# Gated memory attention, masked cross-attention and a feed-forward layer with residuals

A Trainium2 kernel in raw Bass, and a series of changes to it. Each change is traced through the code, then its result is given.

Four of the five engine programs walk one list of steps: `prologue()` first, then `body(nt)` for `nt` equal to 1 or `KT`, chosen at run time by `short_flag`, which the vector engine computes from the mask. The `nt` = 1 plan attends only to key tile `HOT` of each batch; the `KT` plan attends to all four key tiles, one head per unit. The tensor engine writes scores, spreads and projections into PSUM banks, the scalar and vector engines evacuate them (often as a high and a low part), and the Pool engine normalises probabilities into the four-slot ring `probs`. Semaphores such as `pe["spread"]` and `dve["rcp"]` order the engines, with waits on scores computed by `score_no`. The sync and scalar queues load the inputs, each group on its own semaphore, and `stage` holds `wq`, `wo` and `w2` in turn.

## The inputs

The reference program's inputs, by name, type and shape:

~~~text
x: float32 [4, 256, 256]
ctx_1024: float32 [4, 512, 128]
mask_BxS2_bk0: bool [4, 512]
L0_xattn_W_mem: float32 [256, 128]
L0_xattn_W_gate: float32 [256, 512]
L0_xattn_b_gate: float32 [256]
L0_xattn_norm_w: float32 [256]
L1_xattn_ln_q_g: float32 [256]
L1_xattn_ln_q_b: float32 [256]
L1_xattn_Wq: float32 [256, 1024]
L1_xattn_Wkv: float32 [128, 2048]
L1_xattn_Wo: float32 [1024, 256]
L1_xattn_attn_gate: float32 [1]
L1_xattn_ln_ff_g: float32 [256]
L1_xattn_ln_ff_b: float32 [256]
L1_xattn_W1: float32 [256, 1024]
L1_xattn_W2: float32 [1024, 256]
L1_xattn_ff_gate: float32 [1]
~~~

## The kernel

This version passes the check below. Parts that the changes do not touch are left out, as marked.

~~~python
from contextlib import ExitStack
import concourse.bass as bass
from concourse import mybir
F32 = mybir.dt.float32
F32R = mybir.dt.float32r
BF16 = mybir.dt.bfloat16
U8 = mybir.dt.uint8
I32 = mybir.dt.int32
ALU = mybir.AluOpType
ACT = mybir.ActivationFunctionType
AX_X = mybir.AxisListType.X
P = 128
BANK = 512
HI, LO = 0, 1
MASKED = -(2.0 ** 100)
RMS_EPS = 1e-6
LN_EPS = 1e-5
def gated_attention_block(nc, x, ctx_in, mask, w_mem, w_gate, b_gate, norm_w, lnq_g, lnq_b, wq, wkv, wo,
                          attn_gate, lnf_g, lnf_b, w1, w2, ff_gate, out):
    B, N, D = x.shape
    M, E = ctx_in.shape[1:]
    INNER = wq.shape[1]
    FF = w1.shape[1]
    DH = 64
    H = INNER // DH
    T = N // P
    KT = M // P
    K = D // P
    PAIRS = H // 2
    FM = FF // P
    HOT = KT - 1
    assert (T, KT, K, DH * 2, D, E) == (2, 4, 2, P, 2 * P, P)
    def prologue():
        yield ("xT", 0)
        yield ("y", 0)
        yield ("ctxT", 0)
        yield ("scores", "ctx", 0, 0)
        yield ("exp", "ctx", 0, 0)
        yield ("norm", "ctx", 0, 0)
        yield ("weights",)
        for b in range(1, B):
            yield ("ctxT", b)
        yield ("spread", "ctx", 0, 0)
        yield ("k", "hot", 0)
        yield ("k", "hot", 1)
        yield ("u", 0)
        yield ("k", "hot", 2)
        yield ("k", "hot", 3)
        yield ("gate", 0)
        yield ("fuse", 0)
        yield ("rms", 0)
        yield ("k", "hot", 4)
        yield ("k", "hot", 5)
        yield ("ln1", 0)
        yield ("xT", 1)
        yield ("mask",)
        yield ("k", "hot", 6)
        yield ("k", "hot", 7)
        yield ("splitq",)
        yield ("xhat", 0)
        yield ("y", 1)
        yield ("xhT", 0)
        yield ("scores", "ctx", 1, 0)
        yield ("exp", "ctx", 1, 0)
        yield ("qbias",)
        yield ("q", 0, 0)
        yield ("norm", "ctx", 1, 0)
        for s in range(KT):
            yield ("v", "hot", s, 0)
            yield ("v", "hot", s, 1)
        yield ("splito",)
    def body(nt):
        units = 4 * nt
        def between(b, slot):
            more = b + 1 < B
            if slot == 0:
                before = [("spread", "ctx", b + 1, 0)] if more else [("x2hat", 0)]
                before.append(("q", b, 1))
                after = [("u", b + 1)] if more else [("h2T", 0, 0), ("q", b, 2)]
            elif slot == 1:
                before = [("gate", b + 1)] if more else [("q", b, 3), ("x2hat", 1)]
                after = [("fuse", b + 1), ("q", b, 2), ("rms", b + 1)] if more else [("h2T", 0, 1), ("split1",)]
            elif slot == 2:
                before = [("ln1", b + 1), ("q", b, 3)] if more else [("hbias",)]
                after = [("xhat", b + 1)] if more else []
                if b + 2 < B:
                    after += [("xT", b + 2), ("y", b + 2)]
            else:
                before = [("xhT", b + 1)] if more else []
                after = [("q", b + 1, 0)] if more else []
                if b + 2 < B:
                    after = [("scores", "ctx", b + 2, 0), ("exp", "ctx", b + 2, 0), ("norm", "ctx", b + 2, 0)] + after
            return before, after
        held = None
        owed = None
        def use():
            yield ("av", *held)
        for b in range(B):
            if nt > 1:
                if held:
                    yield ("spread", "head", *held)
                    if owed:
                        yield ("wo", *owed)
                    yield from use()
                    owed, held = (held[0], held[1] // nt), None
                for pair in range(PAIRS):
                    yield ("k", b, pair)
                for s in range(KT):
                    yield ("v", b, s, 0)
                    yield ("v", b, s, 1)
            for u in range(units):
                slot = u // nt
                before, after = between(b, slot) if u % nt == nt - 1 else ([], [])
                if held:
                    yield ("spread", "head", *held)
                yield ("scores", "head", b, u)
                yield ("exp", "head", b, u)
                projected, owed = owed, None
                if projected:
                    yield ("wo", *projected)
                yield from before
                yield ("norm", "head", b, u)
                if held:
                    yield from use()
                    if (held[1] + 1) % nt == 0:
                        owed = (held[0], held[1] // nt)
                if projected and projected[1] == 3:
                    yield ("ln2", projected[0])
                yield from after
# ... lines 130 to 155 left out
    with ExitStack() as stack:
        def sb(name, shape, dt=F32):
            return stack.enter_context(nc.sbuf_tensor(name, shape, dt))
        def sem(name):
            return stack.enter_context(nc.semaphore(name))
        def psum(name, shape):
            return stack.enter_context(nc.psum_tensor(name, shape, F32))
# ... lines 163 to 206 left out
        RING = 4
# ... lines 208 to 227 left out
        GEN, PROJ, SC, SPREAD, CONTEXT = bank[0:2], bank[2], bank[3:5], bank[5:7], bank[7]
# ... lines 229 to 250 left out
        PRO = list(prologue())
        plans = {nt: PRO + list(body(nt)) for nt in (1, KT)}
        def counts(nt):
            seen, place = {}, {}
            for st in plans[nt]:
                seen[st[0]] = seen.get(st[0], 0) + 1
                place[st] = seen[st[0]]
            return place
        class Path:
            def __init__(self, nt):
                self.nt = nt
                self.plan = plans[nt]
# ... lines 263 to 273 left out
            def bank(self, st, i=0):
                return GEN[self.use[(st, i)] % len(GEN)]
# ... lines 276 to 292 left out
            def score_no(self, kind, b, u, t):
                return T * (self.at[("scores", kind, b, u)] - 1) + t
            def last_unit(self, pair):
                return (2 * pair + 1) // self.heads
            def quads(self, b, u):
                return 4 * b + (u + 1) // self.nt
            def keys_of(self, b):
                return "hot" if self.nt == 1 else b
        paths = {nt: Path(nt) for nt in (1, KT)}
        def split_matmul(bank_ap, lhs, rhs, start, stop):
            for n, (a, c) in enumerate(((HI, HI), (HI, LO), (LO, HI))):
                last = nc.tensor.matmul(bank_ap, lhs(a), rhs(c), start=start and n == 0, stop=stop and n == 2)
            return last
        def spread_to(eng, path, st, t):
            kind, b, u = st[1:]
            if kind == "ctx":
                if b:
                    eng.wait_ge(pe["u"], b)
                return ctx_probsT[:, :, t * P:(t + 1) * P]
            unit = b * path.units + u
            if unit >= 2:
                eng.wait_ge(pe["av"], unit - 1)
            return probsT[:, unit % 2, :, t * P:(t + 1) * P]
        block = stack.enter_context(nc.Block())
        @block.sync
        def _(sp):
            def load(dst, src, s):
                sp.dma_start(dst, src).then_inc(s, 16)
            def load_x(b):
                load(x_sb[:, b * T:(b + 1) * T, :], x[b].rearrange("(t p) d -> p t d", p=P), x_in[b])
            def load_ctx(b):
                load(ctx_sb[:, b * KT:(b + 1) * KT, :], ctx_in[b].rearrange("(t p) e -> p t e", p=P), ctx_in_sem[b])
            load_x(0)
            load(wmem_sb[:, :, :], w_mem.rearrange("(p k) e -> p k e", k=K), w_in["wmem"])
            load_ctx(0)
            load(wgate_sb[:, :, :], w_gate.rearrange("(k p) f -> p k f", p=P), w_in["wgate"])
            load(bgate_row[:, :], b_gate.rearrange("(a d) -> a d", a=1), w_in["bgate"])
            for b in range(1, B):
                load_ctx(b)
            load(wkv_sb[:, :], wkv, w_in["wkv"])
            load(mask_u8[:, :], mask.rearrange("(a b) m -> a (b m)", a=1), w_in["mask"])
            load(stage[:, :].rearrange("p (k n) -> p k n", k=K), wq.rearrange("(p k) n -> p k n", k=K), w_in["wq"])
            for b in range(1, B):
                load_x(b)
            load(w1_sb[:, :, :], w1.rearrange("(p k) n -> p k n", k=K), w_in["w1"])
            sp.wait_ge(act["wsplit"], 1)
            sp.wait_ge(dve["wsplit"], 1)
            sp.wait_ge(pe["qbias"], 1)
            load(stage[:, :].rearrange("p (i n) -> p i n", n=D), wo.rearrange("(i p) n -> p i n", p=P), w_in["wo"])
            sp.wait_ge(act["wsplit"], 2)
            sp.wait_ge(pool["wsplit"], 1)
            load(stage[:, :].rearrange("p (i n) -> p i n", n=D), w2.rearrange("(i p) n -> p i n", p=P), w_in["w2"])
            for b in range(B):
                for t in range(T):
                    sp.wait_ge(dve["out"], b * T + t + 1)
                    sp.dma_start(out[b, t * P:(t + 1) * P, :], x_sb[:, b * T + t, :]).then_inc(out_done, 16)
            sp.wait_ge(out_done, 16 * B * T)
        @block.gpsimd
        def _(gp):
            nc.gpsimd.memset(ident[:, :], 0.0).then_inc(pool_step, 1)
            nc.gpsimd.memset(ones_row[:, :], 1.0).then_inc(const_ready, 1)
            nc.gpsimd.memset(ones_bf[:, :], 1.0).then_inc(const_ready, 1)
            gp.wait_ge(pool_step, 1)
            nc.gpsimd.affine_select(out=ident[:, :], in_=ident[:, :], compare_op=ALU.not_equal, fill=1.0, base=0,
                                    pattern=[[-1, P]], channel_multiplier=1).then_inc(const_ready, 1)
            nc.gpsimd.memset(half_pow[:, :], -0.5).then_inc(const_ready, 1)
            nc.gpsimd.memset(k_split[0:DH, :, :, 1, :], 0.0).then_inc(const_ready, 1)
            gp.wait_ge(const_ready, 5)
            nc.gpsimd.memset(k_split[DH:P, :, :, 0, :], 0.0).then_inc(const_ready, 1)
            def run(path, plan):
                for st in plan:
                    c = path.at[st]
                    if st[0] == "norm":
                        for t in range(T):
                            n = path.score_no(*st[1:], t)
                            r, hb = n % RING, (path.heads if st[1] == "head" else 1)
                            gp.wait_ge(dve["rcp"], n + 1)
                            if n >= RING:
                                gp.wait_ge(pe["spread"], n - RING + 1)
                            nc.gpsimd.tensor_tensor(
                                probs[:, r, :].rearrange("p (h k) -> p h k", h=hb),
                                expd[:, r, :].rearrange("p (h k) -> p h k", h=hb),
                                row_rcp[:, r, 0:hb].rearrange("p (h k) -> p h k", k=1).to_broadcast([P, hb, BANK // hb]),
                                ALU.mult).then_inc(pool["probs"], 1)
                    elif st[0] == "rms":
                        gp.wait_ge(dve["ms"], c)
                        if c > 1:
                            gp.wait_ge(dve["ve"], c - 1)
                        nc.gpsimd.tensor_tensor(rms_r[:, :], ms[:, :], half_pow[:, :], ALU.pow).then_inc(pool["rms"], 1)
                    elif st[0] == "ln1":
                        gp.wait_ge(dve["ve"], c)
                        if c > 1:
                            gp.wait_ge(dve["xhat"], c - 1)
                        nc.gpsimd.tensor_tensor(rstd[:, :], ve[:, :], half_pow[:, :], ALU.pow).then_inc(pool["rstd"], 1)
                    elif st[0] == "ln2":
                        gp.wait_ge(dve["ve2"], c)
                        nc.gpsimd.tensor_tensor(rstd2[:, st[1], :], ve2[:, st[1], :], half_pow[:, :], ALU.pow
                                                ).then_inc(pool["rstd2"], 1)
                    elif st[0] == "splito":
                        gp.wait_ge(act["wsplit"], 2)
                        nc.gpsimd.tensor_tensor(wo_pair[:, LO, :], stage[:, :], wo_pair[:, HI, :].bitcast(F32),
                                                ALU.subtract).then_inc(pool["wsplit"], 1)
            gp.wait_ge(const_ready, 6)
            run(paths[1], PRO)
            gp.wait_ge(flag_ready, 1)
            short = gp.value_load(short_flag[0:1, 0:1], min_val=0, max_val=1)
            with gp.If(short == 1):
                run(paths[1], paths[1].plan[len(PRO):])
            with gp.Else():
                run(paths[KT], paths[KT].plan[len(PRO):])
        @block.scalar
        def _(sc):
            with nc.allow_non_contiguous_dma(reason="single values"):
                sc.dma_start(gates[:, 0:1], attn_gate.rearrange("(a c) -> a c", a=1).to_broadcast([P, 1])
                             ).then_inc(w_in["gates"], 16)
                sc.dma_start(gates[:, 1:2], ff_gate.rearrange("(a c) -> a c", a=1).to_broadcast([P, 1])
                             ).then_inc(w_in["gates"], 16)
            sc.dma_start(normw_sb[:, :], norm_w.rearrange("(a d) -> a d", a=1).to_broadcast([P, D])
                         ).then_inc(w_in["normw"], 16)
            for i, v in enumerate((lnq_g, lnq_b, lnf_g, lnf_b)):
                sc.dma_start(lncol[:, i, :], v.rearrange("(p k) -> p k", k=K)).then_inc(w_in["lncol"], 16)
            def run(path, plan):
                for st in plan:
                    kind, c = st[0], path.at[st]
                    if kind == "xT":
                        b = st[1]
                        sc.wait_ge(pe["xT"], c)
                        if b:
                            sc.wait_ge(pe["gate"], T * b)
                        nc.scalar.copy(xT, path.bank(st)[:, :].rearrange("p (k n) -> p k n", k=K)
                                       ).then_inc(act["xT"], 1)
                    elif kind == "weights":
                        sc.wait_ge(pe["gatew"], 3)
                        nc.scalar.copy(gate_mem[:, D:2 * D].rearrange("e (p k) -> e k p", k=K),
                                       path.bank(st, 2)[:, 0:D].rearrange("e (k p) -> e k p", k=K)
                                       ).then_inc(act["gatew"], 1)
                    elif kind == "mask":
                        sc.wait_ge(w_in["gates"], 32)
                        nc.scalar.activation(gates[:, 2:4], gates[:, 0:2], ACT.Tanh).then_inc(gates_ready, 1)
                    elif kind == "y":
                        sc.wait_ge(pe["y"], c)
                        if c > 1:
                            sc.wait_ge(pe["scores"], path.score_no("ctx", st[1] - 1, 0, T - 1) + 1)
                        nc.scalar.activation(yT, path.bank(st)[:, 0:N], ACT.Copy, scale=D ** -0.5
                                             ).then_inc(act["y"], 1)
                    elif kind == "exp":
                        for t in range(T):
                            n = path.score_no(*st[1:], t)
                            r, hb = n % RING, (path.heads if st[1] == "head" else 1)
# ... lines 442 to 474 left out
                    elif kind == "xhT":
                        sc.wait_ge(pe["xhT"], c)
                        if c > 1:
                            sc.wait_ge(pe["q"], path.at[("q", st[1] - 1, 3)])
                        nc.scalar.copy(xhT_pair[:, HI, :, :], path.bank(st)[:, :].rearrange("p (k n) -> p k n", k=K)
                                       ).then_inc(act["xhT"], 1)
                    elif kind == "k":
                        sc.wait_ge(pe["k"], c)
# ... lines 483 to 501 left out
                    elif kind == "splitq":
                        sc.wait_ge(w_in["wq"], 16)
                        sc.wait_ge(dve["qscale"], 1)
                        for k in range(K):
                            last = nc.scalar.activation(wq_p[:, HI, k, :], wq_raw[:, k, :], ACT.Copy,
                                                        scale=q_scale[:, k:k + 1])
                        last.then_inc(act["wsplit"], 1)
                    elif kind == "splito":
                        sc.wait_ge(w_in["wo"], 16)
                        nc.scalar.copy(wo_pair[:, HI, :], stage[:, :]).then_inc(act["wsplit"], 1)
                    elif kind == "split1":
                        sc.wait_ge(w_in["w1"], 16)
                        sc.wait_ge(pe["q"], path.at[("q", B - 1, 3)])
                        for k in range(K):
# ... lines 516 to 518 left out
                    elif kind == "split2":
                        sc.wait_ge(w_in["w2"], 16)
                        sc.wait_ge(pe["scores"], path.score_no("head", B - 1, path.units - 1, T - 1) + 1)
                        nc.scalar.copy(w2_pair[:, HI, :, :], stage[:, :].rearrange("p (i n) -> p i n", n=D)
# ... lines 523 to 552 left out
            run(paths[1], PRO)
            sc.wait_ge(flag_ready, 1)
            short = sc.value_load(short_flag[0:1, 0:1], min_val=0, max_val=1)
            with sc.If(short == 1):
# ... lines 557 to 560 left out
        def _(ve_):
            def chain(ins):
                flag_count[0] += 1
                ins.then_inc(flag_step, 1)
                ve_.wait_ge(flag_step, flag_count[0])
            flag_count = [0]
            def norm_stats(tiles, dst, b_tiles):
                for i, t in enumerate(tiles):
                    last = nc.vector.bn_stats(stats[:, i, :], x_sb[:, t, :])
                chain(last)
                for i, t in enumerate(tiles):
                    last = nc.vector.bn_aggr(dst[:, b_tiles + i, :], stats[:, i, :])
                chain(last)
            def run(path, plan):
                for st in plan:
                    kind, c = st[0], path.at[st]
                    if kind == "ctxT":
                        ve_.wait_ge(pe["ctxT"], c)
                        nc.vector.tensor_copy(ctxT[:, st[1], :], path.bank(st)[:, :]).then_inc(dve["ctxT"], 1)
                    elif kind == "weights":
                        for i, dst in enumerate((gate_xT, gate_cT)):
                            ve_.wait_ge(pe["gatew"], i + 1)
                            nc.vector.tensor_copy(dst[:, :, :], path.bank(st, i)[:, :].rearrange("p (k n) -> p k n", k=K)
                                                  ).then_inc(dve["gatew"], 1)
                        ve_.wait_ge(pe["gatem"], 1)
                        nc.vector.tensor_copy(gate_mem[:, 0:D], path.bank(st, 3)[:, 0:D]).then_inc(dve["gatem"], 1)
                    elif kind == "mask":
                        ve_.wait_ge(w_in["mask"], 16)
                        nc.vector.tensor_scalar(mask_bias[:, :], mask_u8[:, :], 1.0, -MASKED, ALU.subtract, ALU.mult
                                                ).then_inc(dve["mask"], 1)
                        chain(nc.vector.reduce_max(tile_any[:, :], mask_u8[:, :].rearrange("a (t n) -> a t n", n=P), AX_X))
                        any_v = tile_any[:, :].rearrange("a (b t) -> a b t", t=KT)
                        chain(nc.vector.reduce_max(flag_work[:, 0:B], any_v[:, :, 0:HOT], AX_X))
                        chain(nc.vector.tensor_scalar(flag_work[:, B:2 * B], flag_work[:, 0:B], -1.0, 1.0, ALU.mult, ALU.add))
                        chain(nc.vector.tensor_tensor(flag_work[:, 2 * B:3 * B], flag_work[:, B:2 * B], any_v[:, :, HOT], ALU.mult))
                        nc.vector.tensor_reduce(short_flag[:, :], flag_work[:, 2 * B:3 * B], AX_X, ALU.min).then_inc(flag_ready, 1)
                    elif kind == "qbias":
                        ve_.wait_ge(pe["qbias"], 1)
                        nc.vector.tensor_scalar(q_bias[:, :], path.bank(st)[:, 0:PAIRS], DH ** -0.5, None, ALU.mult
                                                ).then_inc(dve["qbias"], 1)
                    elif kind == "hbias":
                        ve_.wait_ge(pe["hbias"], 1)
                        nc.vector.tensor_copy(h_bias[:, :], path.bank(st)[:, 0:FM]).then_inc(dve["hbias"], 1)
                    elif kind == "scores":
                        for t in range(T):
                            n = path.score_no(*st[1:], t)
                            r, hb = n % RING, (path.heads if st[1] == "head" else 1)
                            ve_.wait_ge(pe["scores"], n + 1)
                            nc.vector.tensor_reduce(neg_max[:, r, 0:hb],
                                                    SC[n % 2][:, :].rearrange("p (h k) -> p h k", h=hb),
                                                    AX_X, ALU.max, negate=True).then_inc(dve["negmax"], 1)
                    elif kind == "norm":
                        for t in range(T):
# ... lines 614 to 637 left out
                    elif kind == "ln1":
                        b = st[1]
                        ve_.wait_ge(pool["rms"], c)
                        if c == 1:
                            ve_.wait_ge(w_in["normw"], 16)
                        for t in range(T):
                            last = nc.vector.scalar_tensor_tensor(
# ... lines 645 to 650 left out
                    elif kind == "xhat":
                        b = st[1]
                        ve_.wait_ge(pool["rstd"], c)
                        if c > 1:
                            ve_.wait_ge(pe["xhT"], c - 1)
                        for t in range(T):
                            last = nc.vector.tensor_scalar(xhat[:, t, :], x_sb[:, b * T + t, :], mean_var[:, t, 0:1],
                                                           rstd[:, t:t + 1], ALU.subtract, ALU.mult)
                        last.then_inc(dve["xhat"], 1)
                    elif kind == "xhT":
                        ve_.wait_ge(act["xhT"], c)
                        nc.vector.tensor_tensor(xhT_pair[:, LO, :, :],
                                                path.bank(st)[:, :].rearrange("p (k n) -> p k n", k=K),
                                                xhT_pair[:, HI, :, :].bitcast(F32), ALU.subtract
                                                ).then_inc(dve["xhT"], 1)
                    elif kind == "k":
                        ve_.wait_ge(pe["k"], c)
# ... lines 668 to 677 left out
                    elif kind == "q":
                        b, j = st[1:]
                        ve_.wait_ge(pe["q"], c)
                        if c == 1:
                            ve_.wait_ge(dve["qbias"], 1)
                        if b:
                            ve_.wait_ge(pe["scores"],
                                        path.score_no("head", b - 1, path.last_unit(2 * j + 1), T - 1) + 1)
                        for i in range(2):
                            pair = 2 * j + i
                            last = nc.vector.tensor_scalar(q_sb[:, pair, :], path.bank(st)[:, i * N:(i + 1) * N],
                                                           q_bias[:, pair:pair + 1], None, ALU.add)
                        last.then_inc(dve["q"], 1)
                    elif kind == "av":
                        b, u = st[1:]
                        if (u + 1) % path.nt == 0:
                            g = path.quads(b, u)
                            ve_.wait_ge(act["o"], g)
                            nc.vector.tensor_tensor(oT_pair[:, LO, (g - 1) % 2, :, :],
                                                    CONTEXT[:, :].rearrange("p (j n) -> p j n", j=2),
                                                    oT_pair[:, HI, (g - 1) % 2, :, :].bitcast(F32), ALU.subtract
                                                    ).then_inc(dve["o"], 1)
                    elif kind == "splitq":
                        ve_.wait_ge(act["wsplit"], 1)
                        for k in range(K):
                            last = nc.vector.scalar_tensor_tensor(
                                wq_p[:, LO, k, :], wq_raw[:, k, :], q_scale[:, k:k + 1],
                                wq_p[:, HI, k, :].bitcast(F32), ALU.mult, ALU.subtract)
                        last.then_inc(dve["wsplit"], 1)
                    elif kind == "split1":
                        ve_.wait_ge(act["wsplit"], 3)
                        for k in range(K):
                            last = nc.vector.scalar_tensor_tensor(
                                w1_p[:, LO, k, :], w1_sb[:, k, :], lncol[:, 2, k:k + 1],
                                w1_p[:, HI, k, :].bitcast(F32), ALU.mult, ALU.subtract)
                        last.then_inc(dve["wsplit"], 1)
                    elif kind == "split2":
                        ve_.wait_ge(act["wsplit"], 4)
                        nc.vector.tensor_tensor(w2_pair[:, LO, :, :], stage[:, :].rearrange("p (i n) -> p i n", n=D),
                                                w2_pair[:, HI, :, :].bitcast(F32), ALU.subtract
                                                ).then_inc(dve["wsplit"], 1)
                    elif kind == "wo" and st[2] == 3:
# ... lines 720 to 723 left out
                        nc.vector.scalar_tensor_tensor(
                            x_sb[:, b * T:b * T + T, :], PROJ[:, :].rearrange("p (t n) -> p t n", t=T),
                            gates[:, 2:3], x_sb[:, b * T:b * T + T, :], ALU.mult, ALU.add).then_inc(dve["wo"], 1)
                    elif kind == "ln2":
                        b = st[1]
# ... lines 729 to 732 left out
                    elif kind == "x2hat":
                        b = st[1]
                        ve_.wait_ge(pool["rstd2"], path.at[("ln2", b)])
                        if c == 1:
                            ve_.wait_ge(pe["xhT"], B)
                        else:
                            ve_.wait_ge(pe["h2T"], c - 1)
# ... lines 740 to 752 left out
                        f, m = st[1:]
                        ve_.wait_ge(act["geluhi"], c)
                        nc.vector.tensor_tensor(gelu_pair[:, m, LO, :], expd[:, (c - 1) % RING, :],
                                                gelu_pair[:, m, HI, :].bitcast(F32), ALU.subtract
                                                ).then_inc(dve["gelu"], 1)
                    elif kind == "ff2":
                        f, i = st[1:]
                        tile = 2 * T * f + i
                        ve_.wait_ge(pe["ff2"], c)
                        nc.vector.scalar_tensor_tensor(
                            x_sb[:, tile, :], path.bank(st)[:, 0:D], gates[:, 3:4], x_sb[:, tile, :],
                            ALU.mult, ALU.add).then_inc(dve["out"], 1)
            ve_.wait_ge(w_in["lncol"], 64)
            nc.vector.tensor_scalar(q_scale[:, :], lncol[:, 0, :], DH ** -0.5, None, ALU.mult).then_inc(dve["qscale"], 1)
            ve_.wait_ge(dve["qscale"], 1)
            run(paths[1], PRO)
            before = flag_count[0]
            ve_.wait_ge(flag_ready, 1)
            short = ve_.value_load(short_flag[0:1, 0:1], min_val=0, max_val=1)
            with ve_.If(short == 1):
                run(paths[1], paths[1].plan[len(PRO):])
            with ve_.Else():
                flag_count[0] = before
                run(paths[KT], paths[KT].plan[len(PRO):])
        @block.tensor
        def _(te):
            def free(path, st, i=0):
                for s, v in path.bank_free(st, i):
                    te.wait_ge(s, v)
            def run(path, plan):
                for st in plan:
# ... lines 784 to 793 left out
                    elif kind == "ctxT":
                        b = st[1]
                        te.wait_ge(ctx_in_sem[b], 16)
                        free(path, st)
                        for j in range(KT):
                            last = nc.tensor.transpose(path.bank(st)[:, j * P:(j + 1) * P], ctx_sb[:, b * KT + j, :],
                                                       ident[:, :])
                        last.then_inc(pe["ctxT"], 1)
                    elif kind == "weights":
                        te.wait_ge(w_in["wgate"], 16)
                        for i in range(2):
                            free(path, st, i)
                            for k in range(K):
                                for dt in range(K):
                                    last = nc.tensor.transpose(
                                        path.bank(st, i)[:, k * D + dt * P:k * D + (dt + 1) * P],
                                        wgate_sb[:, dt, i * D + k:(i + 1) * D:K], ident[:, :])
                            last.then_inc(pe["gatew"], 1)
                        free(path, st, 2)
                        for k in range(K):
                            last = nc.tensor.transpose(path.bank(st, 2)[:, k * P:(k + 1) * P], wmem_sb[:, k, :],
                                                       ident[:, :])
                        last.then_inc(pe["gatew"], 1)
                        te.wait_ge(dve["gatew"], 2)
                        free(path, st, 3)
                        for k in range(K):
                            last = nc.tensor.matmul(path.bank(st, 3)[:, 0:D], wmem_sb[:, k, :], gate_cT[:, k, :],
                                                    start=k == 0, stop=k == K - 1)
                        last.then_inc(pe["gatem"], 1)
                    elif kind in ("qbias", "hbias"):
                        if kind == "qbias":
                            te.wait_ge(w_in["wq"], 16)
                            te.wait_ge(w_in["lncol"], 64)
                        else:
                            te.wait_ge(w_in["w1"], 16)
                        free(path, st)
                        shift = lncol[:, 1 if kind == "qbias" else 3, :]
# ... lines 831 to 836 left out
                    elif kind == "y":
                        if c == 1:
                            te.wait_ge(w_in["wmem"], 16)
                        te.wait_ge(act["xT"], c)
                        free(path, st)
# ... lines 842 to 845 left out
                    elif kind == "scores":
                        what, b, u = st[1:]
                        for t in range(T):
# ... lines 849 to 852 left out
                            if what == "ctx":
                                if t == 0:
                                    te.wait_ge(act["y"], path.at[("y", b)])
                                    te.wait_ge(dve["ctxT"], path.at[("ctxT", b)])
                                last = nc.tensor.matmul(SC[n % 2][:, :], yT[:, toks], ctxT[:, b, :],
                                                        start=True, stop=True)
# ... lines 859 to 902 left out
                    elif kind == "gate":
                        te.wait_ge(act["u"], c)
                        if c == 1:
                            te.wait_ge(dve["gatem"], 1)
                            te.wait_ge(act["gatew"], 1)
                            te.wait_ge(w_in["bgate"], 16)
                        for t in range(T):
                            toks = slice(t * P, (t + 1) * P)
# ... lines 911 to 919 left out
                    elif kind in ("xhT", "h2T"):
                        te.wait_ge(dve["xhat" if kind == "xhT" else "x2hat"], c)
                        free(path, st)
                        for k in range(K):
# ... lines 924 to 927 left out
                    elif kind == "k":
                        b, pair = st[1:]
                        if c == 1:
                            te.wait_ge(w_in["wkv"], 16)
                            te.wait_ge(dve["ctxT"], B)
                        free(path, st)
                        keys = ctxT[:, :, HOT * P:M] if b == "hot" else ctxT[:, b, :]
# ... lines 935 to 945 left out
                    elif kind == "q":
                        b, j = st[1:]
                        if j == 0:
                            te.wait_ge(dve["xhT"], path.at[("xhT", b)])
                            if b == 0:
                                te.wait_ge(dve["wsplit"], 1)
# ... lines 952 to 959 left out
                    elif kind == "av":
# ... lines 961 to 965 left out
                        if u == 0:
                            values = path.at[("v", path.keys_of(b), KT - 1, 1)] // 2
                            te.wait_ge(act["v"], values)
                            te.wait_ge(dve["v"], values)
                        if u % path.nt == 0:
                            done = path.quads(b, u) - (1 if path.nt == 1 else 0)
# ... lines 972 to 1027 left out
            run(paths[1], PRO)
            te.wait_ge(flag_ready, 1)
            te.wait_ge(dve["mask"], 1)
            short = te.value_load(short_flag[0:1, 0:1], min_val=0, max_val=1)
            with te.If(short == 1):
# ... lines 1033 to 1035 left out
_INS = ['x', 'ctx_1024', 'mask_BxS2_bk0', 'L0_xattn_W_mem', 'L0_xattn_W_gate', 'L0_xattn_b_gate', 'L0_xattn_norm_w',
        'L1_xattn_ln_q_g', 'L1_xattn_ln_q_b', 'L1_xattn_Wq', 'L1_xattn_Wkv', 'L1_xattn_Wo', 'L1_xattn_attn_gate',
        'L1_xattn_ln_ff_g', 'L1_xattn_ln_ff_b', 'L1_xattn_W1', 'L1_xattn_W2', 'L1_xattn_ff_gate']
def kernel(**inputs):
# ... lines 1040 to 1045 left out
    for name in _INS:
        a = _np.ascontiguousarray(inputs[name])
        arrays[f"in_{name}_dram"] = a
        args.append(nc.dram_tensor(f"in_{name}_dram", a.shape, _mybir.dt.from_np(a.dtype), kind="ExternalInput").ap())
    shape = inputs['x'].shape
    args.append(nc.dram_tensor("out_0_dram", shape, _mybir.dt.float32, kind="ExternalOutput").ap())
# ... lines 1052 to 1055 left out
~~~

## The check

Each version is built for the chip and then run in the instruction-level simulator with its race detector on. The run must end, and the outputs must be finite and agree with the reference within bounds. A version can fail by a data race (a PSUM bank conflict among them), a semaphore race, a deadlock, NaN or inf, wrong values, a read of memory that it has not written, or a refusal by the build. The simulator fills memory that was never written with NaN and refuses most reads of bytes that still belong to an earlier tile.

## Change 1, to the kernel above

~~~diff
--- before.py
+++ after.py
@@ -110,7 +110,7 @@
                     yield ("v", b, s, 1)
             for u in range(units):
                 slot = u // nt
-                before, after = between(b, slot) if u % nt == nt - 1 else ([], [])
+                before, after = between(b, slot) if u % nt == (0 if slot == 0 else nt - 1) else ([], [])
                 if held:
                     yield ("spread", "head", *held)
                 yield ("scores", "head", b, u)
@@ -323,18 +323,18 @@
             def load_ctx(b):
                 load(ctx_sb[:, b * KT:(b + 1) * KT, :], ctx_in[b].rearrange("(t p) e -> p t e", p=P), ctx_in_sem[b])
             load_x(0)
+            load_ctx(0)
             load(wmem_sb[:, :, :], w_mem.rearrange("(p k) e -> p k e", k=K), w_in["wmem"])
-            load_ctx(0)
             load(wgate_sb[:, :, :], w_gate.rearrange("(k p) f -> p k f", p=P), w_in["wgate"])
+            load(mask_u8[:, :], mask.rearrange("(a b) m -> a (b m)", a=1), w_in["mask"])
             load(bgate_row[:, :], b_gate.rearrange("(a d) -> a d", a=1), w_in["bgate"])
+            load(stage[:, :].rearrange("p (k n) -> p k n", k=K), wq.rearrange("(p k) n -> p k n", k=K), w_in["wq"])
             for b in range(1, B):
                 load_ctx(b)
+            load(w1_sb[:, :, :], w1.rearrange("(p k) n -> p k n", k=K), w_in["w1"])
             load(wkv_sb[:, :], wkv, w_in["wkv"])
-            load(mask_u8[:, :], mask.rearrange("(a b) m -> a (b m)", a=1), w_in["mask"])
-            load(stage[:, :].rearrange("p (k n) -> p k n", k=K), wq.rearrange("(p k) n -> p k n", k=K), w_in["wq"])
             for b in range(1, B):
                 load_x(b)
-            load(w1_sb[:, :, :], w1.rearrange("(p k) n -> p k n", k=K), w_in["w1"])
             sp.wait_ge(act["wsplit"], 1)
             sp.wait_ge(dve["wsplit"], 1)
             sp.wait_ge(pe["qbias"], 1)
@@ -426,7 +426,6 @@
                         nc.scalar.copy(gate_mem[:, D:2 * D].rearrange("e (p k) -> e k p", k=K),
                                        path.bank(st, 2)[:, 0:D].rearrange("e (k p) -> e k p", k=K)
                                        ).then_inc(act["gatew"], 1)
-                    elif kind == "mask":
                         sc.wait_ge(w_in["gates"], 32)
                         nc.scalar.activation(gates[:, 2:4], gates[:, 0:2], ACT.Tanh).then_inc(gates_ready, 1)
                     elif kind == "y":
@@ -593,7 +592,7 @@
                         chain(nc.vector.reduce_max(flag_work[:, 0:B], any_v[:, :, 0:HOT], AX_X))
                         chain(nc.vector.tensor_scalar(flag_work[:, B:2 * B], flag_work[:, 0:B], -1.0, 1.0, ALU.mult, ALU.add))
                         chain(nc.vector.tensor_tensor(flag_work[:, 2 * B:3 * B], flag_work[:, B:2 * B], any_v[:, :, HOT], ALU.mult))
-                        nc.vector.tensor_reduce(short_flag[:, :], flag_work[:, 2 * B:3 * B], AX_X, ALU.min).then_inc(flag_ready, 1)
+                        nc.vector.tensor_reduce(short_flag[:, :], flag_work[:, 0:B], AX_X, ALU.min).then_inc(flag_ready, 1)
                     elif kind == "qbias":
                         ve_.wait_ge(pe["qbias"], 1)
                         nc.vector.tensor_scalar(q_bias[:, :], path.bank(st)[:, 0:PAIRS], DH ** -0.5, None, ALU.mult
~~~

The change runs slot 0's `between` steps at that slot's first unit, reorders the sync loads, moves the scalar Tanh from `mask` into `weights`, and computes `short_flag` from `flag_work[:, 0:B]`. Two things are to be checked: whether the path that `short_flag` selects is valid for the mask, and whether spreads in that path follow score order, so that `pe["spread"]` guards each reuse of `probs`.

`flag_work[:, 0:B]` holds, per batch, the maximum over key tiles 0 to `HOT - 1`. The old flag was 1 only if all of these were 0 and every hot tile had an open key. The kernel above passes, yet in its own `KT` plan `norm` of unit 1, which is to rewrite ring slots 2 and 3, stands ahead of `("spread", "ctx", 1, 0)`, their reader, which waits until unit 3. So the check's mask gives the old flag 1 and early maxima of 0. The new minimum is 0: every engine that branches takes the `KT` plan, whose keys are `ctxT[:, b, :]`, all four tiles.

In that plan slot 0's steps now stand in unit 0. Scores run ctx 0 (0, 1), ctx 1 (2, 3), unit 0 (4, 5), unit 1 (6, 7), and spreads run in the same order. `norm` of score 6 waits for count 3, the spread of score 2, which last used slot 2. In later batches ctx b+2 is scored after unit 15 and its spread stands after that unit's spread and ahead of that of the next batch's unit 0.

The Tanh waits for two loads of 16 issued before `run`; each moved load keeps its semaphore.

Verdict: it passes the check.

Result: the version passed the check.

## Change 2, on top of change 1

~~~diff
--- before.py
+++ after.py
@@ -31,44 +31,49 @@
     HOT = KT - 1
     assert (T, KT, K, DH * 2, D, E) == (2, 4, 2, P, 2 * P, P)
     def prologue():
+        yield ("mask",)
         yield ("xT", 0)
+        yield ("ctxT", 0)
         yield ("y", 0)
-        yield ("ctxT", 0)
         yield ("scores", "ctx", 0, 0)
         yield ("exp", "ctx", 0, 0)
         yield ("norm", "ctx", 0, 0)
         yield ("weights",)
         for b in range(1, B):
             yield ("ctxT", b)
+        yield ("splitq",)
+        yield ("qbias",)
         yield ("spread", "ctx", 0, 0)
         yield ("k", "hot", 0)
         yield ("k", "hot", 1)
         yield ("u", 0)
         yield ("k", "hot", 2)
-        yield ("k", "hot", 3)
+        yield ("splito",)
         yield ("gate", 0)
         yield ("fuse", 0)
         yield ("rms", 0)
+        yield ("k", "hot", 3)
         yield ("k", "hot", 4)
         yield ("k", "hot", 5)
         yield ("ln1", 0)
         yield ("xT", 1)
-        yield ("mask",)
         yield ("k", "hot", 6)
         yield ("k", "hot", 7)
-        yield ("splitq",)
-        yield ("xhat", 0)
         yield ("y", 1)
-        yield ("xhT", 0)
         yield ("scores", "ctx", 1, 0)
         yield ("exp", "ctx", 1, 0)
-        yield ("qbias",)
+        yield ("xhat", 0)
+        yield ("v", "hot", 0, 0)
+        yield ("v", "hot", 0, 1)
+        yield ("v", "hot", 1, 0)
+        yield ("xhT", 0)
+        yield ("v", "hot", 1, 1)
+        yield ("norm", "ctx", 1, 0)
+        yield ("v", "hot", 2, 0)
+        yield ("v", "hot", 2, 1)
         yield ("q", 0, 0)
-        yield ("norm", "ctx", 1, 0)
-        for s in range(KT):
-            yield ("v", "hot", s, 0)
-            yield ("v", "hot", s, 1)
-        yield ("splito",)
+        yield ("v", "hot", 3, 0)
+        yield ("v", "hot", 3, 1)
     def body(nt):
         units = 4 * nt
         def between(b, slot):
@@ -322,18 +327,25 @@
                 load(x_sb[:, b * T:(b + 1) * T, :], x[b].rearrange("(t p) d -> p t d", p=P), x_in[b])
             def load_ctx(b):
                 load(ctx_sb[:, b * KT:(b + 1) * KT, :], ctx_in[b].rearrange("(t p) e -> p t e", p=P), ctx_in_sem[b])
+            load(mask_u8[:, :], mask.rearrange("(a b) m -> a (b m)", a=1), w_in["mask"])
             load_x(0)
-            load_ctx(0)
             load(wmem_sb[:, :, :], w_mem.rearrange("(p k) e -> p k e", k=K), w_in["wmem"])
             load(wgate_sb[:, :, :], w_gate.rearrange("(k p) f -> p k f", p=P), w_in["wgate"])
-            load(mask_u8[:, :], mask.rearrange("(a b) m -> a (b m)", a=1), w_in["mask"])
-            load(bgate_row[:, :], b_gate.rearrange("(a d) -> a d", a=1), w_in["bgate"])
-            load(stage[:, :].rearrange("p (k n) -> p k n", k=K), wq.rearrange("(p k) n -> p k n", k=K), w_in["wq"])
             for b in range(1, B):
                 load_ctx(b)
+            with nc.allow_non_contiguous_dma(reason="a few values per partition"):
+                for i, v in enumerate((lnq_g, lnq_b, lnf_g, lnf_b)):
+                    load(lncol[:, i, :], v.rearrange("(p k) -> p k", k=K), w_in["lncol"])
+            load(wkv_sb[:, :], wkv, w_in["wkv"])
+            load(stage[:, :].rearrange("p (k n) -> p k n", k=K), wq.rearrange("(p k) n -> p k n", k=K), w_in["wq"])
+            load(bgate_row[:, :], b_gate.rearrange("(a d) -> a d", a=1), w_in["bgate"])
+            load_x(1)
+            load(normw_sb[:, :], norm_w.rearrange("(a d) -> a d", a=1).to_broadcast([P, D]), w_in["normw"])
+            with nc.allow_non_contiguous_dma(reason="single values"):
+                for i, v in enumerate((attn_gate, ff_gate)):
+                    load(gates[:, i:i + 1], v.rearrange("(a c) -> a c", a=1).to_broadcast([P, 1]), w_in["gates"])
             load(w1_sb[:, :, :], w1.rearrange("(p k) n -> p k n", k=K), w_in["w1"])
-            load(wkv_sb[:, :], wkv, w_in["wkv"])
-            for b in range(1, B):
+            for b in range(2, B):
                 load_x(b)
             sp.wait_ge(act["wsplit"], 1)
             sp.wait_ge(dve["wsplit"], 1)
@@ -402,15 +414,7 @@
                 run(paths[KT], paths[KT].plan[len(PRO):])
         @block.scalar
         def _(sc):
-            with nc.allow_non_contiguous_dma(reason="single values"):
-                sc.dma_start(gates[:, 0:1], attn_gate.rearrange("(a c) -> a c", a=1).to_broadcast([P, 1])
-                             ).then_inc(w_in["gates"], 16)
-                sc.dma_start(gates[:, 1:2], ff_gate.rearrange("(a c) -> a c", a=1).to_broadcast([P, 1])
-                             ).then_inc(w_in["gates"], 16)
-            sc.dma_start(normw_sb[:, :], norm_w.rearrange("(a d) -> a d", a=1).to_broadcast([P, D])
-                         ).then_inc(w_in["normw"], 16)
-            for i, v in enumerate((lnq_g, lnq_b, lnf_g, lnf_b)):
-                sc.dma_start(lncol[:, i, :], v.rearrange("(p k) -> p k", k=K)).then_inc(w_in["lncol"], 16)
+            sc.dma_start(ctx_sb[:, 0:KT, :], ctx_in[0].rearrange("(t p) e -> p t e", p=P)).then_inc(ctx_in_sem[0], 16)
             def run(path, plan):
                 for st in plan:
                     kind, c = st[0], path.at[st]
@@ -426,6 +430,7 @@
                         nc.scalar.copy(gate_mem[:, D:2 * D].rearrange("e (p k) -> e k p", k=K),
                                        path.bank(st, 2)[:, 0:D].rearrange("e (k p) -> e k p", k=K)
                                        ).then_inc(act["gatew"], 1)
+                    elif kind == "ln1" and c == 1:
                         sc.wait_ge(w_in["gates"], 32)
                         nc.scalar.activation(gates[:, 2:4], gates[:, 0:2], ACT.Tanh).then_inc(gates_ready, 1)
                     elif kind == "y":
@@ -592,7 +597,7 @@
                         chain(nc.vector.reduce_max(flag_work[:, 0:B], any_v[:, :, 0:HOT], AX_X))
                         chain(nc.vector.tensor_scalar(flag_work[:, B:2 * B], flag_work[:, 0:B], -1.0, 1.0, ALU.mult, ALU.add))
                         chain(nc.vector.tensor_tensor(flag_work[:, 2 * B:3 * B], flag_work[:, B:2 * B], any_v[:, :, HOT], ALU.mult))
-                        nc.vector.tensor_reduce(short_flag[:, :], flag_work[:, 0:B], AX_X, ALU.min).then_inc(flag_ready, 1)
+                        nc.vector.tensor_reduce(short_flag[:, :], flag_work[:, 2 * B:3 * B], AX_X, ALU.min).then_inc(flag_ready, 1)
                     elif kind == "qbias":
                         ve_.wait_ge(pe["qbias"], 1)
                         nc.vector.tensor_scalar(q_bias[:, :], path.bank(st)[:, 0:PAIRS], DH ** -0.5, None, ALU.mult
~~~

The change reorders `prologue()`, moves the scalar-queue loads to sync and `load_ctx(0)` to scalar, places the Tanh at the first `ln1`, and restores the `short_flag` source. Two things are to be checked: whether every wait in the new order is met by work that no engine has queued behind that wait, and whether each moved load still brings its semaphore to the awaited count before its buffer is read.

Sync issues all its loads from `mask` to the last `load_x` ahead of its first `sp.wait_ge`, so waits on those need no engine. The early scalar `splito` waits for `w_in["wo"]`; sync issues that load after `act["wsplit"]` 1, `dve["wsplit"]` 1 and `pe["qbias"]` 1. These come from `splitq` and `qbias`, which precede `splito` in the plan. Pool's `splito` needs only `act["wsplit"]` 2. `xT` 1 waits for `pe["gate"]` 2, from the earlier `gate` 0. The first hot `k` waits for `dve["ctxT"]` B, after all `ctxT` steps. `mask` waits for its load and, in `chain`, for the vector engine's own preceding instructions, and raises `flag_ready` inside the prologue. None of these waits has its source queued behind it.

Context 0 is loaded once, on the scalar queue, and awaited at 16. The four `lncol` loads give 64, which the vector engine awaits before `q_scale`. The two `gates` loads give 32, awaited before the Tanh; `normw` gives 16, awaited in `ln1`. `load_x(1)` and `range(2, B)` issue each x once.

The restored flag picks `nt` = 1 only where tiles 0 to 2 are closed, and slot 0 keeps its place in the `KT` plan.

Verdict: it passes the check.

Result: the version passed the check.

## Change 3, on top of change 2

~~~diff
--- before.py
+++ after.py
@@ -702,6 +702,10 @@
                                                     oT_pair[:, HI, (g - 1) % 2, :, :].bitcast(F32), ALU.subtract
                                                     ).then_inc(dve["o"], 1)
                     elif kind == "splitq":
+                        ve_.wait_ge(w_in["lncol"], 64)
+                        nc.vector.tensor_scalar(q_scale[:, :], lncol[:, 0, :], DH ** -0.5, None, ALU.mult
+                                                ).then_inc(dve["qscale"], 1)
+                        ve_.wait_ge(dve["qscale"], 1)
                         ve_.wait_ge(act["wsplit"], 1)
                         for k in range(K):
                             last = nc.vector.scalar_tensor_tensor(
@@ -766,9 +770,6 @@
                         nc.vector.scalar_tensor_tensor(
                             x_sb[:, tile, :], path.bank(st)[:, 0:D], gates[:, 3:4], x_sb[:, tile, :],
                             ALU.mult, ALU.add).then_inc(dve["out"], 1)
-            ve_.wait_ge(w_in["lncol"], 64)
-            nc.vector.tensor_scalar(q_scale[:, :], lncol[:, 0, :], DH ** -0.5, None, ALU.mult).then_inc(dve["qscale"], 1)
-            ve_.wait_ge(dve["qscale"], 1)
             run(paths[1], PRO)
             before = flag_count[0]
             ve_.wait_ge(flag_ready, 1)
~~~

The change moves the vector engine's computation of `q_scale`, with its wait on `w_in["lncol"]`, from ahead of the prologue into the vector `splitq` step. Two things are to be checked: whether every reader of `q_scale` and `lncol` remains ordered after the data it needs, and whether the waits on `dve["qscale"]` and `act["wsplit"]` between the vector and scalar `splitq` steps form no cycle.

`q_scale` is read in the two `splitq` steps. The scalar one waits for `dve["qscale"]` 1. The vector one writes `q_scale`, increments that semaphore and waits for it before its own read; the Trainium skill's page "VectorE: DVE Perf Modes" states that the pipeline drain alone does not make such a same-engine read safe, so this wait orders it. `lncol` receives four loads of 16, and the vector step waits for 64 first. Its later read in `split1` lies in the body, behind that wait on the same queue. The tensor engine's `qbias` has its own wait for 64, and `hbias` follows it. Every reader shown stays ordered.

Inside vector `splitq` the order is `lncol`, the write, `dve["qscale"]`, then `act["wsplit"]` 1. Scalar `splitq` needs `w_in["wq"]` 16, from a load that sync issues before any wait, and `dve["qscale"]` 1, which the vector engine raises before it waits for `act["wsplit"]`. The chain runs vector, scalar, vector and never returns to its start. Both queues meet `splitq` at the same point of the plan, so neither has a later step's work in front of it.

Verdict: it passes the check.

Result: the version passed the check.

## Change 4, to the kernel above

~~~diff
--- before.py
+++ after.py
@@ -323,18 +323,18 @@
             def load_ctx(b):
                 load(ctx_sb[:, b * KT:(b + 1) * KT, :], ctx_in[b].rearrange("(t p) e -> p t e", p=P), ctx_in_sem[b])
             load_x(0)
+            load_ctx(0)
             load(wmem_sb[:, :, :], w_mem.rearrange("(p k) e -> p k e", k=K), w_in["wmem"])
-            load_ctx(0)
             load(wgate_sb[:, :, :], w_gate.rearrange("(k p) f -> p k f", p=P), w_in["wgate"])
+            load(mask_u8[:, :], mask.rearrange("(a b) m -> a (b m)", a=1), w_in["mask"])
             load(bgate_row[:, :], b_gate.rearrange("(a d) -> a d", a=1), w_in["bgate"])
+            load(stage[:, :].rearrange("p (k n) -> p k n", k=K), wq.rearrange("(p k) n -> p k n", k=K), w_in["wq"])
             for b in range(1, B):
                 load_ctx(b)
+            load(w1_sb[:, :, :], w1.rearrange("(p k) n -> p k n", k=K), w_in["w1"])
             load(wkv_sb[:, :], wkv, w_in["wkv"])
-            load(mask_u8[:, :], mask.rearrange("(a b) m -> a (b m)", a=1), w_in["mask"])
-            load(stage[:, :].rearrange("p (k n) -> p k n", k=K), wq.rearrange("(p k) n -> p k n", k=K), w_in["wq"])
             for b in range(1, B):
                 load_x(b)
-            load(w1_sb[:, :, :], w1.rearrange("(p k) n -> p k n", k=K), w_in["w1"])
             sp.wait_ge(act["wsplit"], 1)
             sp.wait_ge(dve["wsplit"], 1)
             sp.wait_ge(pe["qbias"], 1)
@@ -426,7 +426,6 @@
                         nc.scalar.copy(gate_mem[:, D:2 * D].rearrange("e (p k) -> e k p", k=K),
                                        path.bank(st, 2)[:, 0:D].rearrange("e (k p) -> e k p", k=K)
                                        ).then_inc(act["gatew"], 1)
-                    elif kind == "mask":
                         sc.wait_ge(w_in["gates"], 32)
                         nc.scalar.activation(gates[:, 2:4], gates[:, 0:2], ACT.Tanh).then_inc(gates_ready, 1)
                     elif kind == "y":
~~~

The change reorders the loads on the sync queue and moves the scalar engine's Tanh over `gates` from the `mask` step to the end of the `weights` step. Two things are to be checked: whether the wait on `w_in["gates"]` in `weights` can be met without later scalar work, and whether each reordered load, that into `stage` included, is still awaited through its own semaphore before its data is read.

The scalar program issues `sc.dma_start(gates[:, 0:1], ...)` and `sc.dma_start(gates[:, 1:2], ...)` before `run`, each adding 16 to `w_in["gates"]`. `weights` now waits for 32, the sum of both. The Trainium skill's page "DMA: Bandwidth & Descriptors" says that only the full count shows that all data has landed, and 32 is the full count for the pair. Both loads are ahead of the wait on the scalar queue, so no later scalar work is needed. `weights` occurs once and precedes `wo` and `ff2`, the readers of `gates[:, 2:4]`.

On sync the order changes, but every load keeps its target and its semaphore. `ctxT` waits for `ctx_in_sem[b]`, `y` for `wmem`, `weights` for `wgate`, `mask` for `mask`, `gate` for `bgate`, `k` for `wkv`, `hbias` and `split1` for `w1`. None of these loads follows an `sp.wait_ge`.

The `wq` load into `stage` moves earlier but is still the first write of that buffer, awaited in `splitq` and `qbias`. The `wo` load still follows `act["wsplit"]` 1, `dve["wsplit"]` 1 and `pe["qbias"]` 1, so `stage` is not overwritten under a reader.

Verdict: it passes the check.

Result: the version passed the check.

## Change 5, on top of change 2

~~~diff
--- before.py
+++ after.py
@@ -31,24 +31,18 @@
     HOT = KT - 1
     assert (T, KT, K, DH * 2, D, E) == (2, 4, 2, P, 2 * P, P)
     def prologue():
-        yield ("mask",)
         yield ("xT", 0)
         yield ("ctxT", 0)
+        yield ("weights",)
         yield ("y", 0)
         yield ("scores", "ctx", 0, 0)
         yield ("exp", "ctx", 0, 0)
-        yield ("norm", "ctx", 0, 0)
-        yield ("weights",)
         for b in range(1, B):
             yield ("ctxT", b)
-        yield ("splitq",)
+        yield ("norm", "ctx", 0, 0)
+        yield ("spread", "ctx", 0, 0)
         yield ("qbias",)
-        yield ("spread", "ctx", 0, 0)
-        yield ("k", "hot", 0)
-        yield ("k", "hot", 1)
         yield ("u", 0)
-        yield ("k", "hot", 2)
-        yield ("splito",)
         yield ("gate", 0)
         yield ("fuse", 0)
         yield ("rms", 0)
@@ -702,6 +696,10 @@
                                                     oT_pair[:, HI, (g - 1) % 2, :, :].bitcast(F32), ALU.subtract
                                                     ).then_inc(dve["o"], 1)
                     elif kind == "splitq":
+                        ve_.wait_ge(w_in["lncol"], 64)
+                        nc.vector.tensor_scalar(q_scale[:, :], lncol[:, 0, :], DH ** -0.5, None, ALU.mult
+                                                ).then_inc(dve["qscale"], 1)
+                        ve_.wait_ge(dve["qscale"], 1)
                         ve_.wait_ge(act["wsplit"], 1)
                         for k in range(K):
                             last = nc.vector.scalar_tensor_tensor(
@@ -766,9 +764,6 @@
                         nc.vector.scalar_tensor_tensor(
                             x_sb[:, tile, :], path.bank(st)[:, 0:D], gates[:, 3:4], x_sb[:, tile, :],
                             ALU.mult, ALU.add).then_inc(dve["out"], 1)
-            ve_.wait_ge(w_in["lncol"], 64)
-            nc.vector.tensor_scalar(q_scale[:, :], lncol[:, 0, :], DH ** -0.5, None, ALU.mult).then_inc(dve["qscale"], 1)
-            ve_.wait_ge(dve["qscale"], 1)
             run(paths[1], PRO)
             before = flag_count[0]
             ve_.wait_ge(flag_ready, 1)
~~~

The change takes `mask`, `splitq`, `splito` and three hot `k` steps out of `prologue()`, puts `weights` ahead of `y`, and moves the computation of `q_scale` into vector `splitq`. Two things are to be checked: whether the tensor engine's reads of `wmem_sb` in `weights` follow a wait on `w_in["wmem"]`, and whether every wait on `flag_ready` and the `wsplit` semaphores has a step that satisfies it.

The tensor engine's only printed wait on `w_in["wmem"]` stands in `y` under `c == 1`. `weights` now precedes `y` and awaits no load but `w_in["wgate"]` before it reads `wmem_sb`. Sync issues `wmem` ahead of `wgate`. These reads follow no wait on `w_in["wmem"]`. The tensor engine runs on to its first unmet wait.

That wait is in `("q", 0, 0)`: after `dve["xhT"]` it executes `te.wait_ge(dve["wsplit"], 1)`. The count is 0, for `splitq`, the only vector split step of the prologue, is gone. The remaining sources, `split1` and `split2`, lie in the vector body. The vector engine does not get there: its own `("q", 0, 0)` waits for `pe["q"]` 1, which the tensor engine raises in the step where it stands. Tensor waits for vector, and vector for tensor.

Sync holds at `act["wsplit"]` 1, for scalar `splitq` is gone too. Pool, past its prologue, holds at `flag_ready` 1, which the missing `mask` step would raise. The run does not end.

Verdict: it deadlocks.

Result: the version deadlocked.

~~~text
DeadlockException: Deadlock detected!
simulate(): machine quiescent with 6 timeline(s) still parked — deadlock:
  Core 0: PE waits for DVE, DVE waits for PE.
  The program has branches, so an instruction said to be still to come may never run.
  Core 0: PE is stuck at I-4113 (EventSemaphore, just before kernel.py:303): dve_wsplit (Sem185) is 0 and must be >= 1. DVE I-2680 (TensorScalarPtr, kernel.py:712) would add 1, but comes 239 instructions after I-2274, where DVE is stuck; 3 more instructions would add to it.
  Core 0: DVE is stuck at I-2274 (EventSemaphore, just before kernel.py:686): pe_q (Sem140) is 0 and must be >= 1. PE I-4125 (Matmult, kernel.py:303) would add 1, but comes 12 instructions after I-4113, where PE is stuck; 30 more instructions would add to it.
[cut]
~~~
